# A change to a kernel

A Trainium2 kernel in raw Bass for eight cores. Each change is traced through the code before it is run; then its result is given, and at the end why.

## The reference

~~~python
import numpy as np
import jax
import jax.numpy as jnp
def _softmax(x, axis=-1):
    return jax.nn.softmax(x, axis=axis)
def _gelu(x):
    return jax.nn.gelu(x, approximate=True)
def _silu(x):
    return jax.nn.silu(x)
def _sigmoid(x):
    return jax.nn.sigmoid(x)
def _layernorm(x, axis=-1, eps=1e-5):
    m = jnp.mean(x, axis=axis, keepdims=True)
    v = jnp.var(x, axis=axis, keepdims=True)
    return (x - m) / jnp.sqrt(v + eps)
def _scatter_add(tgt, idx, src, axis=0):
    return tgt.at[idx].add(src)
def _segment_sum(src, seg, n):
    return jax.ops.segment_sum(src, seg, n)
kernel_name = 'mk_seq_postln_d1_jaxref_1024_d3841e'
def setup_inputs(seed: int = 0):
    np.random.seed(seed)
    _w = jnp.asarray
    def _L0_attn_setup():
        import jax, jax.numpy as jnp
        import numpy as np
        import math
        B, T, C = (2, 2048, 1024)
        H = 16
        D = C // H
        def alibi_slopes(n_heads):
            start = 2.0 ** (-2.0 ** (-(math.log2(n_heads) - 3)))
            return jnp.asarray([start * start ** i for i in range(n_heads)], dtype=jnp.float32)
        key = jax.random.key(seed)
        ks = jax.random.split(key, 6)
        x = jax.random.normal(ks[0], (B, T, C), dtype=jnp.float32)
        W_attn = jax.random.normal(ks[1], (C, 3 * C), dtype=jnp.float32) * 0.02
        b_attn = jnp.zeros((3 * C,), dtype=jnp.float32)
        W_proj = jax.random.normal(ks[2], (C, C), dtype=jnp.float32) * 0.02
        b_proj = jnp.zeros((C,), dtype=jnp.float32)
        temperature = jnp.ones((1,), dtype=jnp.float32) * 2.0
        return {'x': x, 'W_attn': W_attn, 'b_attn': b_attn, 'W_proj': W_proj, 'b_proj': b_proj, 'temperature': temperature}
    _L0_attn_in = _L0_attn_setup()
    def _L0_ffn_setup():
        import jax, jax.numpy as jnp
        import numpy as np
        D_IN, D_HID = (1024, 4096)
        def _ternary(key, shape):
            return jax.random.randint(key, shape, -1, 2).astype(jnp.float32)
        def _tlin(x, w, s):
            return jnp.einsum('bsi,oi->bso', x, w) * s
        key = jax.random.key(seed)
        ks = jax.random.split(key, 12)
        inv = lambda fan: 1.0 / np.sqrt(fan).astype(np.float32)
        return {'x': jax.random.normal(ks[0], (4, 2048, D_IN), dtype=jnp.float32), 'w1_w': _ternary(ks[1], (D_HID, D_IN)), 'w1_s': jax.random.uniform(ks[2], (D_HID,), dtype=jnp.float32) * inv(D_IN), 'w2_w': _ternary(ks[3], (D_HID, D_IN)), 'w2_s': jax.random.uniform(ks[4], (D_HID,), dtype=jnp.float32) * inv(D_IN), 'h1_w': _ternary(ks[5], (D_HID, D_HID)), 'h1_s': jax.random.uniform(ks[6], (D_HID,), dtype=jnp.float32) * inv(D_HID), 'h2_w': _ternary(ks[7], (D_HID, D_HID)), 'h2_s': jax.random.uniform(ks[8], (D_HID,), dtype=jnp.float32) * inv(D_HID), 'w3_w': _ternary(ks[9], (D_IN, D_HID)), 'w3_s': jax.random.uniform(ks[10], (D_IN,), dtype=jnp.float32) * inv(D_HID)}
    _L0_ffn_in = _L0_ffn_setup()
    _d = {
        "L0_attn_x": _L0_attn_in["x"],
        "L0_attn_W_attn": _L0_attn_in["W_attn"],
        "L0_attn_b_attn": _L0_attn_in["b_attn"],
        "L0_attn_W_proj": _L0_attn_in["W_proj"],
        "L0_attn_b_proj": _L0_attn_in["b_proj"],
        "L0_attn_temperature": _L0_attn_in["temperature"],
        "L0_ffn_w1_w": _L0_ffn_in["w1_w"],
        "L0_ffn_w1_s": _L0_ffn_in["w1_s"],
        "L0_ffn_w2_w": _L0_ffn_in["w2_w"],
        "L0_ffn_w2_s": _L0_ffn_in["w2_s"],
        "L0_ffn_h1_w": _L0_ffn_in["h1_w"],
        "L0_ffn_h1_s": _L0_ffn_in["h1_s"],
        "L0_ffn_h2_w": _L0_ffn_in["h2_w"],
        "L0_ffn_h2_s": _L0_ffn_in["h2_s"],
        "L0_ffn_w3_w": _L0_ffn_in["w3_w"],
        "L0_ffn_w3_s": _L0_ffn_in["w3_s"],
    }
    _x0 = _d["L0_attn_x"]
    _d["L0_attn_x"] = jax.random.normal(jax.random.fold_in(jax.random.key(seed), 1), (4, 4096, 1024), dtype=_x0.dtype)
    del _x0
    return _d
def reference(L0_attn_x, L0_attn_W_attn, L0_attn_b_attn, L0_attn_W_proj, L0_attn_b_proj, L0_attn_temperature, L0_ffn_w1_w, L0_ffn_w1_s, L0_ffn_w2_w, L0_ffn_w2_s, L0_ffn_h1_w, L0_ffn_h1_s, L0_ffn_h2_w, L0_ffn_h2_s, L0_ffn_w3_w, L0_ffn_w3_s):
    def _L0_attn_ref(x, W_attn, b_attn, W_proj, b_proj, temperature):
        import jax, jax.numpy as jnp
        import numpy as np
        import math
        B, T, C = (2, 2048, 1024)
        H = 16
        D = C // H
        def alibi_slopes(n_heads):
            start = 2.0 ** (-2.0 ** (-(math.log2(n_heads) - 3)))
            return jnp.asarray([start * start ** i for i in range(n_heads)], dtype=jnp.float32)
        Bc, Tc, Cc = x.shape
        qkv = x @ W_attn + b_attn
        q, k, v = jnp.split(qkv, 3, axis=-1)
        q = q.reshape(Bc, Tc, H, D)
        k = k.reshape(Bc, Tc, H, D)
        v = v.reshape(Bc, Tc, H, D)
        scale = 1.0 / math.sqrt(D)
        att = jnp.einsum('bqhd,bkhd->bhqk', q, k) * scale
        att = att / temperature
        pos = jnp.arange(Tc, dtype=jnp.float32)
        rel = pos[None, :] - pos[:, None]
        slopes = alibi_slopes(H)
        bias = slopes[:, None, None] * rel[None, :, :]
        causal = pos[None, :] <= pos[:, None]
        bias = jnp.where(causal[None, :, :], bias, -jnp.inf)
        att = att + bias[None, :, :, :]
        w = jax.nn.softmax(att, axis=-1)
        y = jnp.einsum('bhqk,bkhd->bqhd', w, v).reshape(Bc, Tc, Cc)
        return y @ W_proj + b_proj
    def _L0_ffn_ref(x, w1_w, w1_s, w2_w, w2_s, h1_w, h1_s, h2_w, h2_s, w3_w, w3_s):
        import jax, jax.numpy as jnp
        import numpy as np
        D_IN, D_HID = (1024, 4096)
        def _ternary(key, shape):
            return jax.random.randint(key, shape, -1, 2).astype(jnp.float32)
        def _tlin(x, w, s):
            return jnp.einsum('bsi,oi->bso', x, w) * s
        h = jax.nn.silu(_tlin(x, w1_w, w1_s)) * _tlin(x, w2_w, w2_s)
        h = jax.nn.gelu(_tlin(h, h1_w, h1_s), approximate=False)
        h = jax.nn.gelu(_tlin(h, h2_w, h2_s), approximate=False)
        return _tlin(h, w3_w, w3_s)
    x = L0_attn_x
    x = _layernorm(x + _L0_attn_ref(x, L0_attn_W_attn, L0_attn_b_attn, L0_attn_W_proj, L0_attn_b_proj, L0_attn_temperature), axis=-1)
    x = _layernorm(x + _L0_ffn_ref(x, L0_ffn_w1_w, L0_ffn_w1_s, L0_ffn_w2_w, L0_ffn_w2_s, L0_ffn_h1_w, L0_ffn_h1_s, L0_ffn_h2_w, L0_ffn_h2_s, L0_ffn_w3_w, L0_ffn_w3_s), axis=-1)
    return x
~~~

## The kernel

This version passes the check below. Parts that the changes do not touch are left out, as marked.

~~~python
import math
import contextlib
import numpy as np
import ml_dtypes
import concourse.bass as bass
import concourse.mybir as mybir
from concourse.bass_utils import run_bass_kernel_spmd
F32 = mybir.dt.float32
BF16 = mybir.dt.bfloat16
AX = mybir.AxisListType
ALU = mybir.AluOpType
ACT = mybir.ActivationFunctionType
bf16 = ml_dtypes.bfloat16
B, T, C, H, D, HID = 4, 4096, 1024, 16, 64, 4096
NT = 2048
SUBS = ([0, 3, 4, 7, 8, 11, 12, 15], [1, 2, 5, 6, 9, 10, 13, 14])
NEG = -1.0e30
NEG_ROW = -1.0e9
NSLOT = 4
NRING = 3
NPT = 4
DMA = 16
KB = 1024
KR = 72
BLOCKS = [("K", 0), ("K", 1), ("V", 0), ("V", 1), ("K", 2), ("V", 2), ("Q", 0), ("Q", 1), ("Q", 2),
          ("K", 3), ("V", 3), ("Q", 3)] + [(kind, j) for j in range(4, 8) for kind in "KV"]
KQ = [n for n, (kind, _) in enumerate(BLOCKS) if kind != "V"]
VB = [n for n, (kind, _) in enumerate(BLOCKS) if kind == "V"]
def _maxima_jobs():
    jobs = []
    for j in range(16):
        keys = list(range(j + 1)) + [16 + t for t in range(4 * (j // 4) + (2 if j % 4 < 2 else 4))]
        for ch in range((len(keys) + 7) // 8):
            part = keys[8 * ch:8 * ch + 8]
            pieces, i = [], 0
            while i < len(part):
                n = 1
                while i + n < len(part) and (i + n) % 4 and part[i + n] == part[i] + n:
                    n += 1
                tri = 128 * (i + n - 1) if part[i + n - 1] == j else None
                pieces.append((128 * i, part[i], n, tri))
                i += n
            jobs.append((j, ch, 128 * len(part), pieces))
    return jobs
def _score_items():
    items = []
    for J in range(4):
        a, o = 4 * J, 16 + 4 * J
        todo = [[(0, a, 0, 512, True)],
                [(0, a + 1, 128, 384, True)],
                [(0, a + 2, 256, 256, True), (256, o + 2, 256, 256, False)],
                [(0, a + 3, 384, 128, True), (128, o + 3, 256, 256, False)]]
        todo += [[(0, kt, 0, 512, False)] for kt in list(range(a)) + list(range(16, 16 + a))]
        todo += [[(0, o, 0, 512, False)], [(0, o + 1, 0, 512, False)]]
        items += [(J, i == 0, i == len(todo) - 1, p) for i, p in enumerate(todo)]
    return items
P1 = _maxima_jobs()
P2 = _score_items()
N1 = len(P1) + 1
N2 = len(P2)
P2END = [n for n in range(N2) if P2[n][2]]
def _jobs_at(i):
    done = [n for n in range(N1 - 1) if 3 * n // 2 == i]
    return done + ([N1 - 1] if i == N2 - 8 else [])
SEM_NAMES = [
    "bar", "cst", "bvl", "sbcr", "one",
    "a_mm", "a_kq", "a_vv", "stK0", "stK1",
    "mset", "p1mm", "p1mx", "mbf", "mdma",
    "p2mm", "ex", "pv", "yev", "rcp", "vw0", "vw1", "rs0", "rs1", "yw0", "yw1", "yw2", "wpl",
    "yt0", "yt1", "xo0", "xo1", "yn", "xbd", "pj", "za", "st", "ln", "lns", "x2d", "x2b", "tr", "fm",
    "xs0", "xs1", "xs2",
    "w3sl", "g1mm", "g2mm", "sil", "glu", "hmm", "gel", "w3mm", "sc3", "za2", "st2",
    "lnd", "lnds", "ob", "out0", "out1", "out2", "sx0", "sx1", "sx2",
] + [f"lx{j}" for j in range(8)] + [f"lw{n}" for n in range(6)] + [f"sl{i}" for i in range(NSLOT)] \
  + [f"wr{i}" for i in range(NRING)] + [f"wq{c}" for c in range(8)]
def _build():
    nc = bass.Bass("TRN2", target_bir_lowering=False)
    def inp(name, shape, dtype=F32):
        return nc.dram_tensor(name, list(shape), dtype, kind="ExternalInput")
    def scratch(name, shape, dtype):
        return nc.dram_tensor(name, list(shape), dtype, kind="Internal")
    xt = inp("xt", [8, 128, 8, 512])
    x_own = inp("x_own", [NT, C])
    wt = inp("wt", [6, 128, 8, 512])
    b_attn = inp("b_attn", [3 * C])
    wpt = inp("wpt", [128, 8, C])
    b_proj = inp("b_proj", [C])
    temp = inp("temperature", [1])
    w12t = inp("w12t", [16, 128, 4, 8, 128])
    h1t = inp("h1t", [32, 128, 32, 128])
    h2t = inp("h2t", [32, 128, 32, 128])
    w3t = inp("w3t", [8, 128, 4, C])
    w3s = inp("w3s", [C])
    scales_in = inp("scales_in", [128, 4, 32])
    bqk_in = inp("bqk_in", [128, 2, 8])
    ident = inp("ident", [128, 128], BF16)
    tri = inp("tri", [128, 2, 128], BF16)
    krows = inp("krows", [H, 8, T], BF16)
    qrows = inp("qrows", [8, NT], BF16)
    out_h = nc.dram_tensor("out", [NT, C], F32, kind="ExternalOutput")
# ... lines 101 to 103 left out
    vec_scr = scratch("vec_scr", [16, NT], F32)
    x2_scr = scratch("x2_scr", [NT, C], F32)
    ctx = contextlib.ExitStack()
    def at(name, shape, dtype, offset):
        return nc.alloc_sbuf_tensor_at(name, list(shape), dtype, offset=BASE + offset)
    BASE = 16896
    id_bf = at("id_bf", [128, 128], BF16, 0)
    tri_sb = at("tri_sb", [128, 2, 128], BF16, 256)
    scales = at("scales", [128, 4, 32], F32, 768)
    sbc = at("sbc", [128, 1], F32, 1280)
    tmp_bc = at("tmp_bc", [128, 2], F32, 1312)
    bq_f = at("bq_f", [128, 8], F32, 1344)
    bq_s = at("bq_s", [128, 8], F32, 1376)
    bk_sb = at("bk_sb", [128, 8], F32, 1408)
    Mcols = at("Mcols", [128, 16, 4], F32, 1440)
    Mbf = at("Mbf", [128, 16], BF16, 1696)
    Mst = at("Mst", [16, 128], BF16, 1728)
    rs = [at(f"rs{i}", [128, 4], F32, 1984 + 32 * i) for i in range(2)]
    rc = [at(f"rc{i}", [128, 4], F32, 2048 + 32 * i) for i in range(2)]
    lnst = at("lnst", [128, 2, 12], F32, 2112)
    lnmv = at("lnmv", [128, 2, 2], F32, 2208)
    lnw = at("lnw", [128, 6, 2], F32, 2240)
    lnq = at("lnq", [128, 24], F32, 2304)
    V_sb = at("V_sb", [128, 32, 16, 65], BF16, 3 * KB)
    x_fm = at("x_fm", [128, 8, T], BF16, 71 * KB)
    Wa = at("Wa", [128, 6, 8, 512], BF16, 135 * KB)
    kst = [at(f"kst{i}", [128, 8, 512], BF16, (183 + 8 * i) * KB) for i in range(2)]
    bv_bc = at("bv_bc", [128, C], F32, 199 * KB)
    Kh = [at(f"Kh{i}", [KR, T], BF16, (71 + 12 * i) * KB) for i in range(NSLOT)]
    Qh = [at(f"Qh{i}", [KR, NT], BF16, (79 + 12 * i) * KB) for i in range(NSLOT)]
    PT = [at(f"PT{i}", [128, 512], BF16, (119 + i) * KB) for i in range(NPT)]
    yst = [at(f"yst{i}", [65, 512], F32, (123 + 2 * i) * KB) for i in range(3)]
    Wp_sb = at("Wp_sb", [128, 8, C], BF16, 163 * KB)
    bproj = at("bproj", [128, C], F32, 179 * KB)
    yt = [at(f"yt{i}", [128, 8, 256], F32, (3 + 8 * i) * KB) for i in range(2)]
    rt = [at(f"rt{i}", [128, 8, 256], F32, (19 + 8 * i) * KB) for i in range(2)]
    y_n = [at(f"y_n{i}", [128, 8, 256], BF16, (35 + 4 * i) * KB) for i in range(2)]
    xb = [at(f"xb{i}", [128, 2, C], F32, (43 + 8 * i) * KB) for i in range(2)]
    zb = [at(f"z{i}", [128, 2, C], F32, (59 + 8 * i) * KB) for i in range(3)]
    x2bf = [at(f"x2bf{i}", [128, 2, C], BF16, (83 + 4 * i) * KB) for i in range(2)]
    a_buf = at("a_buf", [128, 32, 1024], BF16, 3 * KB)
    b_buf = at("b_buf", [128, 2, 32, 512], BF16, 67 * KB)
    x2f = at("x2f", [128, 2, 8, 1024], BF16, 131 * KB)
    x2r = [at(f"x2r{i}", [128, C], F32, (163 + 4 * i) * KB) for i in range(3)]
    silu_t = at("silu_t", [128, 2, 512], F32, 175 * KB)
    w3s_bc = at("w3s_bc", [128, C], F32, 179 * KB)
    wring = [at(f"wring{i}", [128, 32, 128], BF16, (183 + 8 * i) * KB) for i in range(NRING)]
    psum = ctx.enter_context(nc.psum_tensor("ps", [128, 4096], F32))
    psum_bf = psum.bitcast(BF16)
    def bank(i, p0=0, p1=128, off=0, n=512):
        return psum[p0:p1, 512 * i + off:512 * i + off + n]
    w3_early = [x2f[:, p].rearrange("q c m -> q (c m)") for p in range(2)]
    w3_late = b_buf.rearrange("q s c m -> q (s c m)")
    def w3_rows(p, c):
        where, at_ = (w3_early[p], c) if c < 8 else (w3_late, c - 8)
        return where[:, 1024 * at_:1024 * at_ + 1024]
    S = {nm: ctx.enter_context(nc.semaphore(nm)) for nm in SEM_NAMES}
    def meet(e, n, plain=False):
        (e.nop() if plain else e.drain()).then_inc(S["bar"], 1)
        e.wait_ge(S["bar"], 5 * n)
    def tensor_program(e):
        for n, (kind, j) in enumerate(BLOCKS):
            for r in range(8):
                g = 8 * n + r
                if n >= 1 and n - 1 in KQ:
                    e.wait_ge(S["a_kq"], 8 * KQ.index(n - 1) + r + 1)
                elif n >= 1:
                    e.wait_ge(S["a_vv"], 8 * VB.index(n - 1) + r + 1)
                for c in range(8):
                    if n == 0 and r == 0 and c % 4 == 0:
                        e.wait_ge(S["lx0"], DMA * (c // 4 + 1))
                        e.wait_ge(S["lw0"], DMA * (c // 4 + 1))
                    elif r == 0 and c == 0:
                        e.wait_ge(S[f"lx{j}"], DMA * (2 if j == 0 else 1))
                    if kind == "V":
                        if c == 0 and j == 0 and r < 2:
                            e.wait_ge(S[f"lw{2 + r}"], DMA)
                        mm = e.matmul(bank(r), x_fm[:, c, 512 * j + 128 * (r // 2):512 * j + 128 * (r // 2) + 128],
                                      Wa[:, 2 + r % 2, c, :], start=(c == 0), stop=(c == 7))
                    else:
                        m = (0 if kind == "K" else 4) + r // 4
                        if c == 0 and j == 0 and r % 4 == 0 and m > 0:
                            e.wait_ge(S[f"lw{m}"], DMA)
                        mm = e.matmul(bank(r), Wa[:, m, c, 128 * (r % 4):128 * (r % 4) + 128],
                                      x_fm[:, c, 512 * j:512 * j + 512], start=(c == 0), stop=(c == 7))
                mm.then_inc(S["a_mm"], 1)
        meet(e, 1)
        def maxima(h, i):
            Qs, Ks = Qh[h % NSLOT], Kh[h % NSLOT]
            jb = N1 * h + i
            b0 = 4 + 2 * (jb % 2)
            if i == 0:
                e.wait_ge(S[f"sl{h % NSLOT}"], 4 * DMA * (h // NSLOT + 1))
            if jb >= 2:
                e.wait_ge(S["p1mx"], jb - 1)
            if i < N1 - 1:
                j, _, _, pieces = P1[i]
                for off, kt, n, tr in pieces:
                    mm = e.matmul(psum[0:128, 512 * b0 + off:512 * b0 + off + 128 * n], Qs[0:KR, 128 * j:128 * j + 128],
                                  Ks[0:KR, 128 * kt:128 * (kt + n)], start=True, stop=tr is None)
                    if tr is not None:
                        mm = e.matmul(psum[0:128, 512 * b0 + tr:512 * b0 + tr + 128], id_bf[:], tri_sb[:, 0, :],
                                      start=False, stop=True)
            else:
                e.wait_ge(S["mbf"], h + 1)
                mm = e.transpose(psum_bf[0:16, 1024 * b0:1024 * b0 + 128], Mbf[:], id_bf[:])
            mm.then_inc(S["p1mm"], 1)
        def values(h, i):
            J, first, last, pieces = P2[i]
            idx = N2 * h + i
            e.wait_ge(S["ex"], idx + 1)
            if first and 4 * h + J >= 1:
                e.wait_ge(S["yev"], 4 * h + J)
            for n, (off, kt, q0, nq, _) in enumerate(pieces):
                mm = e.matmul(bank(3, p1=65, off=q0, n=nq), V_sb[:, kt, h, :],
                              PT[idx % NPT][:, off:off + nq],
                              start=first and n == 0, stop=last and n == len(pieces) - 1)
            mm.then_inc(S["pv"], 1)
        def scores(h, i):
            Qs, Ks = Qh[h % NSLOT], Kh[h % NSLOT]
            J, _, _, pieces = P2[i]
            idx = N2 * h + i
            if i == 0:
                e.wait_ge(S["mdma"], DMA * (h + 1))
            if idx >= 3:
                e.wait_ge(S["ex"], idx - 2)
            for off, kt, q0, nq, tr in pieces:
                mm = e.matmul(bank(idx % 3, off=off, n=nq), Ks[0:KR, 128 * kt:128 * kt + 128],
                              Qs[0:KR, 512 * J + q0:512 * J + q0 + nq], start=True, stop=not tr)
                if tr:
                    mm = e.matmul(bank(idx % 3, off=off, n=128), id_bf[:], tri_sb[:, 1, :],
                                  start=False, stop=True)
            mm.then_inc(S["p2mm"], 1)
        for i in range(N1):
            maxima(0, i)
        for h in range(H):
            for i in range(N2):
                scores(h, i)
                if h + 1 < H:
                    for n in _jobs_at(i):
                        maxima(h + 1, n)
                if i >= 2:
                    values(h, i - 2)
                elif h >= 1:
                    values(h - 1, N2 - 2 + i)
        values(H - 1, N2 - 2)
        values(H - 1, N2 - 1)
        meet(e, 2)
        e.wait_ge(S["wpl"], 2 * DMA)
        for g in range(10):
            if g < 8:
                e.wait_ge(S["yn"], g + 1)
                for tt in (2 * g, 2 * g + 1):
                    for nh in range(2):
                        if tt >= 3:
                            e.wait_ge(S["za"], 2 * (tt - 3) + nh + 1)
                        for c in range(8):
                            mm = e.matmul(bank(2 * (tt % 3) + nh), y_n[g % 2][:, c, 128 * (tt % 2):128 * (tt % 2) + 128],
                                          Wp_sb[:, c, 512 * nh:512 * nh + 512], start=(c == 0), stop=(c == 7))
                        mm.then_inc(S["pj"], 1)
            if g >= 2:
                for u in (2 * g - 4, 2 * g - 3):
                    e.wait_ge(S["x2b"], u + 1)
                    if u >= 2:
                        e.wait_ge(S["fm"], u - 1)
                    for c in range(8):
                        mm = e.transpose(psum_bf[0:128, 1024 * (6 + u % 2) + 128 * c:1024 * (6 + u % 2) + 128 * c + 128],
                                         x2bf[u // 2 % 2][:, u % 2, 128 * c:128 * c + 128], id_bf[:])
                    mm.then_inc(S["tr"], 1)
        meet(e, 3)
        for p in range(2):
            for o in range(32):
                n = 80 * p + o // 2
                if o % 2 == 0:
                    e.wait_ge(S[f"wr{n % NRING}"], DMA * (n // NRING + 1))
                for ts_ in range(2):
# ... lines 280 to 285 left out
                    for c in range(8):
                        mm = e.matmul(bank(b0), wring[n % NRING][:, 16 * (o % 2) + c, :],
                                      x2f[:, p, c, 512 * ts_:512 * ts_ + 512],
                                      start=(c == 0), stop=(c == 7))
                    mm.then_inc(S["g1mm"], 1)
                    if k % 64 >= 4:
                        e.wait_ge(S["glu"], k - 3)
                    for c in range(8):
                        mm = e.matmul(bank(b0 + 1), wring[n % NRING][:, 16 * (o % 2) + 8 + c, :],
                                      x2f[:, p, c, 512 * ts_:512 * ts_ + 512],
                                      start=(c == 0), stop=(c == 7))
                    mm.then_inc(S["g2mm"], 1)
            for li in range(2):
                for o in range(32):
# ... lines 300 to 302 left out
                    for ts_ in range(2):
# ... lines 304 to 306 left out
                        elif k % 2 == 0:
                            e.wait_ge(S["sil"], 64 * (p + 1) - 3 + (k % 128) // 2)
                        else:
                            e.wait_ge(S["glu"], 64 * (p + 1) - 3 + (k % 128) // 2)
                        for c in range(32):
                            if o == 0 and li == 0:
                                e.wait_ge(S["glu"], 2 * (32 * p + c) + ts_ + 1)
                            elif o == 0:
                                e.wait_ge(S["gel"], 2 * (64 * p + c) + ts_ + 1)
                            src = (a_buf[:, c, 512 * ts_:512 * ts_ + 512] if li == 0
                                   else b_buf[:, ts_, c, :])
                            mm = e.matmul(bank(k % 8), wring[n % NRING][:, c, :], src,
                                          start=(c == 0), stop=(c == 31))
                        mm.then_inc(S["hmm"], 1)
            for c in range(32):
                if c % 4 == 0:
                    e.wait_ge(S[f"wq{c // 4}"], DMA * (p + 1))
                e.wait_ge(S["gel"], 2 * (64 * p + 32 + c) + 2)
                for q in range(4):
                    for nh in range(2):
                        if c == 0:
                            e.wait_ge(S["gel"], 128 * (p + 1) - 7 + 2 * q + nh)
                        mm = e.matmul(bank(2 * q + nh), a_buf[:, c, 128 * q:128 * q + 128],
                                      w3_rows(p, c)[:, 512 * nh:512 * nh + 512],
                                      start=(c == 0), stop=(c == 31))
                    if c == 31:
                        mm.then_inc(S["w3mm"], 1)
            for q in range(4):
                e.wait_ge(S["za2"], 2 * (8 * p + q) + 2)
                for nh in range(2):
                    for c in range(32):
                        mm = e.matmul(bank(2 * q + nh), a_buf[:, c, 512 + 128 * q:512 + 128 * q + 128],
                                      w3_rows(p, c)[:, 512 * nh:512 * nh + 512],
                                      start=(c == 0), stop=(c == 31))
                mm.then_inc(S["w3mm"], 1)
    def vector_program(e):
        e.wait_ge(S["cst"], 6 * DMA)
# ... lines 344 to 350 left out
        e.wait_ge(S["bvl"], DMA)
        for i, n in enumerate(VB):
            for r in range(8):
                e.wait_ge(S["a_mm"], 8 * n + r + 1)
                e.tensor_tensor(V_sb[:, 4 * i + r // 2, 8 * (r % 2):8 * (r % 2) + 8, 0:64],
                                bank(r).rearrange("p (h c) -> p h c", c=64),
                                bv_bc[:, 512 * (r % 2):512 * (r % 2) + 512], ALU.add).then_inc(S["a_vv"], 1)
        e.wait_ge(S["one"], 1)
        meet(e, 1)
        def row_max(h, i):
            jb = N1 * h + i
            b0 = 4 + 2 * (jb % 2)
            e.wait_ge(S["p1mm"], jb + 1)
            if i < N1 - 1:
                j, ch, width, _ = P1[i]
                if i == 0 and h >= 1:
                    e.wait_ge(S["mbf"], h)
                elif i == 0:
                    e.wait_ge(S["mset"], 1)
                e.reduce_max(Mcols[:, j, ch:ch + 1], psum[0:128, 512 * b0:512 * b0 + width],
                             axis=AX.X).then_inc(S["p1mx"], 1)
                if i == N1 - 2:
                    e.wait_ge(S["p1mx"], jb + 1)
                    if h >= 1:
                        e.wait_ge(S["p1mm"], N1 * h)
                    e.reduce_max(Mbf[:], Mcols[:], axis=AX.X).then_inc(S["mbf"], 1)
            else:
                if h >= 1:
                    e.wait_ge(S["mdma"], DMA * h)
                e.tensor_copy(Mst[:], psum_bf[0:16, 1024 * b0:1024 * b0 + 128]).then_inc(S["p1mx"], 1)
        def recip(n):
            e.wait_ge(S[f"rs{n % 2}"], DMA * (n // 2 + 1))
            if n >= 2:
                e.wait_ge(S[f"vw{n % 2}"], DMA * (n // 2))
            e.reciprocal(rc[n % 2][:], rs[n % 2][:]).then_inc(S["rcp"], 1)
        for i in range(N1):
            row_max(0, i)
        for h in range(H):
            for i in range(N2):
                if i == 9 and h >= 1:
                    recip(4 * h - 1)
                for J in range(3):
                    if i == P2END[J] + 10:
                        recip(4 * h + J)
                if h + 1 < H:
                    for n in _jobs_at(i):
                        row_max(h + 1, n)
        recip(4 * H - 1)
        meet(e, 2)
        for g in range(8):
            zg = zb[g % 3]
            e.wait_ge(S["xbd"], g + 1)
            if g >= 3:
                e.wait_ge(S[f"xs{g % 3}"], DMA * (g // 3))
                e.wait_ge(S["x2b"], 2 * (g - 3) + 2)
            for t in range(2):
                for nh in range(2):
                    q = 4 * g + 2 * t + nh
                    e.wait_ge(S["pj"], q + 1)
                    e.tensor_tensor(zg[:, t, 512 * nh:512 * nh + 512], bank(2 * ((2 * g + t) % 3) + nh),
                                    xb[g % 2][:, t, 512 * nh:512 * nh + 512], ALU.add).then_inc(S["za"], 1)
                for nh in range(2):
                    q = 4 * g + 2 * t + nh
                    e.wait_ge(S["za"], q + 1)
                    e.bn_stats(lnst[:, t, 6 * nh:6 * nh + 6], zg[:, t, 512 * nh:512 * nh + 512]).then_inc(S["st"], 1)
            for t in range(2):
                e.wait_ge(S["st"], 4 * g + 2 * t + 2)
                e.bn_aggr(lnmv[:, t, :], lnst[:, t, :]).then_inc(S["ln"], 1)
            n0 = 8 * g
            e.wait_ge(S["ln"], n0 + 2)
            e.tensor_scalar_add(lnw[:, 0, :], lnmv[:, :, 1], 1e-5).then_inc(S["ln"], 1)
            e.wait_ge(S["ln"], n0 + 3)
            e.reciprocal(lnw[:, 1, :], lnw[:, 0, :]).then_inc(S["ln"], 1)
            e.wait_ge(S["lns"], g + 1)
# ... lines 425 to 436 left out
        for p in range(2):
            for o in range(32):
                for ts_ in range(2):
                    k = 2 * (32 * p + o) + ts_
                    e.wait_ge(S["g2mm"], k + 1)
                    e.wait_ge(S["sil"], k + 1)
                    e.scalar_tensor_tensor(a_buf[:, o, 512 * ts_:512 * ts_ + 512], bank(2 * (k % 4) + 1),
                                           scales[:, 1, o:o + 1], silu_t[:, ts_, :],
                                           ALU.mult, ALU.mult).then_inc(S["glu"], 1)
            if p == 0:
                e.wait_ge(S["w3sl"], DMA)
            for q8 in range(8):
# ... lines 449 to 452 left out
                for nh in range(2):
                    sl_ = slice(512 * nh, 512 * nh + 512)
                    e.scalar_tensor_tensor(silu_t[:, nh, :], bank(2 * (q8 % 4) + nh), 1.0, w3s_bc[:, sl_],
                                           ALU.mult, ALU.mult).then_inc(S["za2"], 1)
                for nh in range(2):
# ... lines 458 to 478 left out
                e.wait_ge(S["lnd"], 7 * tt + 7)
                e.tensor_scalar(z[:], z[:], lnq[:, 12:13], lnq[:, 20:21],
                                ALU.subtract, ALU.mult).then_inc(S["ob"], 1)
    def scalar_program(e):
        e.wait_ge(S["sbcr"], 3)
        for i, n in enumerate(KQ):
            if i >= 2:
                e.wait_ge(S[f"stK{i % 2}"], DMA * (i // 2))
            for r in range(8):
                e.wait_ge(S["a_mm"], 8 * n + r + 1)
                if BLOCKS[n][0] == "K":
                    e.activation(kst[i % 2][:, r, :], bank(r), ACT.Identity,
                                 bias=bk_sb[:, r:r + 1], scale=1.0).then_inc(S["a_kq"], 1)
                else:
                    e.activation(kst[i % 2][:, r, :], bank(r), ACT.Identity,
                                 bias=bq_s[:, r:r + 1], scale=sbc[:, 0:1]).then_inc(S["a_kq"], 1)
        meet(e, 1)
        def y_out(n):
            e.wait_ge(S["pv"], N2 * (n // 4) + P2END[n % 4] + 1)
            if n >= 3:
                e.wait_ge(S[f"yw{n % 3}"], DMA * (n // 3))
                e.wait_ge(S["rcp"], n - 2)
            e.copy(yst[n % 3][:], bank(3, p1=65)).then_inc(S["yev"], 1)
        for h in range(H):
            for i in range(N2):
                idx = N2 * h + i
                width = sum(p[3] for p in P2[i][3])
                e.wait_ge(S["p2mm"], idx + 1)
                if idx >= NPT:
                    e.wait_ge(S["pv"], idx - NPT + 1)
                e.activation(PT[idx % NPT][:, 0:width], bank(idx % 3, n=width), ACT.Exp).then_inc(S["ex"], 1)
                if i == 1 and h >= 1:
                    y_out(4 * h - 1)
                for J in range(3):
                    if i == P2END[J] + 2:
                        y_out(4 * h + J)
        y_out(4 * H - 1)
        meet(e, 2)
        for g in range(10):
            if g < 8:
                e.wait_ge(S["ln"], 8 * g + 4)
                e.activation(lnw[:, 2, :], lnw[:, 1, :], ACT.Sqrt).then_inc(S["lns"], 1)
                for t in range(2):
                    u = 2 * g + t
                    e.wait_ge(S["x2d"], u + 1)
                    if g >= 2:
                        e.wait_ge(S["tr"], u - 3)
                    e.copy(x2bf[g % 2][:, t, :], zb[g % 3][:, t, :]).then_inc(S["x2b"], 1)
            if g >= 2:
                for u in (2 * g - 4, 2 * g - 3):
                    e.wait_ge(S["tr"], u + 1)
                    e.copy(x2f[:, u // 8, :, 128 * (u % 8):128 * (u % 8) + 128],
                           psum_bf[0:128, 1024 * (6 + u % 2):1024 * (7 + u % 2)]
                           .rearrange("p (c m) -> p c m", m=128)).then_inc(S["fm"], 1)
        meet(e, 3)
        for p in range(2):
            for o in range(32):
                for ts_ in range(2):
                    k = 2 * (32 * p + o) + ts_
                    e.wait_ge(S["g1mm"], k + 1)
                    if k >= 2:
                        e.wait_ge(S["glu"], k - 1)
                    if o == 0 and p == 1:
                        e.wait_ge(S["sc3"], 16)
                    e.activation(silu_t[:, ts_, :], bank(2 * (k % 4)), ACT.Silu,
                                 scale=scales[:, 0, o:o + 1]).then_inc(S["sil"], 1)
            for li in range(2):
                for o in range(32):
                    q = 32 * (2 * p + li) + o
                    for ts_ in range(2):
                        k = 2 * q + ts_
                        e.wait_ge(S["hmm"], k + 1)
                        dst = b_buf[:, ts_, o, :] if li == 0 else a_buf[:, o, 512 * ts_:512 * ts_ + 512]
                        e.activation(dst, bank(k % 8), ACT.Gelu,
                                     scale=scales[:, 2 + li, o:o + 1]).then_inc(S["gel"], 1)
            for q8 in range(8):
# ... lines 555 to 557 left out
    def gpsimd_program(e):
        def load_x(j, c0=0, c1=8):
            e.dma_start(out=x_fm[:, c0:c1, 512 * j:512 * j + 512], in_=xt[j, :, c0:c1, :]).then_inc(S[f"lx{j}"], DMA)
        def load_w(m, c0=0, c1=8):
            e.dma_start(out=Wa[:, m, c0:c1, :], in_=wt[m, :, c0:c1, :]).then_inc(S[f"lw{m}"], DMA)
        for c0 in (0, 4):
            if c0:
                e.wait_ge(S["lx0"], DMA)
                e.wait_ge(S["lw0"], DMA)
            load_x(0, c0, c0 + 4)
            load_w(0, c0, c0 + 4)
        load_w(1)
        load_x(1)
        load_w(2)
        load_w(3)
        load_x(2)
        load_w(4)
        load_w(5)
        for j in range(3, 8):
            load_x(j)
        meet(e, 1)
        def load_head(h):
            s = h % NSLOT
            if h >= NSLOT:
                e.wait_ge(S["p2mm"], N2 * (h - NSLOT + 1))
            rows = slice(64 * (h % 2), 64 * (h % 2) + 64)
            e.dma_start(out=Kh[s][0:64, :], in_=K_scr[h // 2, rows, :]).then_inc(S[f"sl{s}"], DMA)
            e.dma_start(out=Qh[s][0:64, :], in_=Q_scr[h // 2, rows, :]).then_inc(S[f"sl{s}"], DMA)
            e.dma_start(out=Kh[s][64:KR, :], in_=krows[h]).then_inc(S[f"sl{s}"], DMA)
            e.dma_start(out=Qh[s][64:KR, :], in_=qrows[:]).then_inc(S[f"sl{s}"], DMA)
        for h in range(NSLOT):
            load_head(h)
        e.dma_start(out=Wp_sb[:], in_=wpt[:]).then_inc(S["wpl"], DMA)
        e.dma_start(out=bproj[:], in_=b_proj[None, :].broadcast_to([128, C])).then_inc(S["wpl"], DMA)
        for h in range(NSLOT, H):
            load_head(h)
        meet(e, 2)
        e.wait_ge(S["wpl"], 2 * DMA)
        for g in range(8):
            e.wait_ge(S[f"yt{g % 2}"], 3 * DMA * (g // 2 + 1))
            if g >= 2:
                e.wait_ge(S["pj"], 4 * (g - 2) + 4)
            e.tensor_tensor(y_n[g % 2][:], yt[g % 2][:], rt[g % 2][:], ALU.mult).then_inc(S["yn"], 1)
            e.wait_ge(S[f"xo{g % 2}"], DMA * (g // 2 + 1))
            for t in range(2):
                ins = e.tensor_tensor(xb[g % 2][:, t, :], xb[g % 2][:, t, :], bproj[:], ALU.add)
            ins.then_inc(S["xbd"], 1)
        def ring_free(n):
            p, m = divmod(n, 80)
            if m < 16:
                e.wait_ge(S["g2mm"], 2 * (32 * p + 2 * m + 2))
            else:
                e.wait_ge(S["hmm"], 2 * (64 * p + m - 15))
        for n in range(NRING):
            e.dma_start(out=wring[n][:], in_=w12t[n].rearrange("q a c m -> q (a c) m")).then_inc(S[f"wr{n}"], DMA)
        meet(e, 3)
        for p in range(2):
            for m in range(80):
                n = 80 * p + m
                if n < NRING:
                    continue
                ring_free(n - NRING)
                src = w12t[m] if m < 16 else (h1t[m - 16] if m < 48 else h2t[m - 48])
                if m < 16:
                    src = src.rearrange("q a c m -> q (a c) m")
                e.dma_start(out=wring[n % NRING][:], in_=src).then_inc(S[f"wr{n % NRING}"], DMA)
                if m in (40, 44):
# ... lines 625 to 627 left out
            for c4 in range(2, 8):
                e.wait_ge(S["hmm"], 128 * (p + 1) - (1 if c4 < 6 else 0))
                e.dma_start(out=w3_late[:, 4096 * (c4 - 2):4096 * (c4 - 2) + 4096],
                            in_=w3t[c4].rearrange("q c m -> q (c m)")).then_inc(S[f"wq{c4}"], DMA)
    def sync_program(e):
# ... lines 633 to 635 left out
        e.dma_start(out=bk_sb[:], in_=bqk_in[:, 1, :]).then_inc(S["cst"], DMA)
        e.dma_start(out=id_bf[:], in_=ident[:]).then_inc(S["cst"], DMA)
        e.dma_start(out=tri_sb[:], in_=tri[:]).then_inc(S["cst"], DMA)
        e.dma_start(out=bv_bc[:], in_=b_attn[None, 2 * C:3 * C].broadcast_to([128, C])).then_inc(S["bvl"], DMA)
        for i, n in enumerate(KQ):
            kind, j = BLOCKS[n]
            e.wait_ge(S["a_kq"], 8 * i + 8)
            dst = (K_scr if kind == "K" else Q_scr)[:, :, 512 * j:512 * j + 512]
            e.dma_start(out=dst.rearrange("o p m -> p o m"), in_=kst[i % 2][:]).then_inc(S[f"stK{i % 2}"], DMA)
        for i in range(2):
            e.wait_ge(S[f"stK{i}"], DMA * (len(KQ) // 2))
        meet(e, 1, plain=True)
        def y_store(n):
            h, J = divmod(n, 4)
            cols = slice(512 * J, 512 * J + 512)
            e.wait_ge(S["yev"], n + 1)
            e.dma_start(out=y_scr[h // 2, 64 * (h % 2):64 * (h % 2) + 64, cols],
                        in_=yst[n % 3][0:64, :]).then_inc(S[f"yw{n % 3}"], DMA)
            if n >= 2:
                e.wait_ge(S["rcp"], n - 1)
            e.dma_start(out=rs[n % 2][:], in_=yst[n % 3][64:65, :])\
                .then_inc(S[f"rs{n % 2}"], DMA)
        def r_store(n):
            h, J = divmod(n, 4)
            e.wait_ge(S["rcp"], n + 1)
            e.dma_start(out=vec_scr[h, 512 * J:512 * J + 512].rearrange("(p m) -> p m", m=4),
                        in_=rc[n % 2][:]).then_inc(S[f"vw{n % 2}"], DMA)
        def m_row(h):
            e.wait_ge(S["p1mx"], N1 * h + N1)
            e.dma_start(out=Qh[h % NSLOT][64:65, :],
                        in_=Mst[:]).then_inc(S["mdma"], DMA)
        m_row(0)
# ... lines 668 to 682 left out
        for i in range(3):
            e.wait_ge(S[f"yw{i}"], DMA * ((4 * H + 2 - i) // 3))
        meet(e, 2, plain=True)
        def load_y(g):
            sem = S[f"yt{g % 2}"]
            cols = slice(256 * g, 256 * g + 256)
            e.dma_start(out=yt[g % 2][:], in_=y_scr[:, :, cols].rearrange("c p m -> p c m")).then_inc(sem, DMA)
            for hh in range(2):
                e.dma_start(out=rt[g % 2][64 * hh:64 * hh + 64],
                            in_=vec_scr[None, hh:H:2, cols].broadcast_to([64, 8, 256])).then_inc(sem, DMA)
            e.dma_start(out=xb[g % 2][:], in_=x_own[cols, :].rearrange("(t p) m -> p t m", p=128)).then_inc(S[f"xo{g % 2}"], DMA)
# ... lines 694 to 707 left out
        for i in range(3):
            e.wait_ge(S[f"xs{i}"], DMA * ((10 - i) // 3))
        meet(e, 3, plain=True)
        e.dma_start(out=w3s_bc[:], in_=w3s[None, :].broadcast_to([128, C])).then_inc(S["w3sl"], DMA)
        for tt in range(3):
# ... lines 713 to 732 left out
_SLOPES = [_slope0 * _slope0 ** i for i in range(H)]
def _bias_parts(pos):
    out = np.zeros((H, 3, len(pos)), dtype=bf16)
    for h in range(H):
        r = _SLOPES[h] * pos.astype(np.float64)
        for i in range(3):
            out[h, i] = r.astype(np.float32).astype(bf16)
            r = r - out[h, i].astype(np.float64)
    return out
def _rank_rows(half):
    pos = np.concatenate([256 * g + np.arange(256) for s in (half, 1 - half) for g in SUBS[s]])
    kr = np.zeros((H, 8, T), dtype=bf16)
    qr = np.zeros((8, NT), dtype=bf16)
    kr[:, 0] = bf16(-1.0)
    kr[:, 1:4] = _bias_parts(pos)
    qr[1:4] = bf16(1.0)
    for J in range(4):
        b = 2 * J + half
        kr[:, 4 + J, NT + 256 * b:NT + 256 * b + 256] = bf16(1.0)
        qr[4 + J, 256 * b:256 * b + 256] = bf16(NEG_ROW)
    return kr, qr
def _triangles():
    row, col = np.arange(128)[:, None], np.arange(128)[None, :]
    return np.ascontiguousarray(np.stack([np.where(col > row, NEG, 0.0),
                                          np.where(row > col, NEG, 0.0)], axis=1)).astype(bf16)
def _tiles(w):
    n, m = w.shape
    return np.ascontiguousarray(w.reshape(n // 128, 128, m // 128, 128).transpose(0, 3, 2, 1))
def _tiles_w12(w1, w2):
    both = np.stack([_tiles(w1), _tiles(w2)], axis=1)
    return np.ascontiguousarray(both.reshape(16, 4, 128, 8, 128).transpose(0, 2, 1, 3, 4))
_NC = None
def kernel(L0_attn_x, L0_attn_W_attn, L0_attn_b_attn, L0_attn_W_proj,
# ... lines 766 to 769 left out
    if _NC is None:
        _NC = _build()
# ... lines 772 to 808 left out
    for c in range(8):
        b, half = c // 2, c % 2
        subs = SUBS[half]
        co = res.results[c]["out"]
        for idx, g in enumerate(subs):
            out[b, 256 * g:256 * g + 256, :] = co[256 * idx:256 * idx + 256, :]
    return out
~~~

## The check

Each version is built for the chip and then run in the instruction-level simulator with its race detector on. The run must end, and the outputs must be finite and agree with the reference within bounds. A version can fail by a data race, a semaphore race, a deadlock, NaN or inf, wrong values, a read of memory that it has not written, or a refusal by the build. The simulator fills memory that was never written with NaN and refuses most reads of bytes that still belong to an earlier tile.

## Change 1, to the kernel above

~~~diff
--- before.py
+++ after.py
@@ -18,7 +18,7 @@
 NEG_ROW = -1.0e9
 NSLOT = 4
 NRING = 3
-NPT = 4
+NPT = 6
 DMA = 16
 KB = 1024
 KR = 72
@@ -59,6 +59,7 @@
 N1 = len(P1) + 1
 N2 = len(P2)
 P2END = [n for n in range(N2) if P2[n][2]]
+P2TRI = [n for n in range(N2) if P2[n][3][0][4]]
 def _jobs_at(i):
     done = [n for n in range(N1 - 1) if 3 * n // 2 == i]
     return done + ([N1 - 1] if i == N2 - 8 else [])
@@ -66,7 +67,7 @@
     "bar", "cst", "bvl", "sbcr", "one",
     "a_mm", "a_kq", "a_vv", "stK0", "stK1",
     "mset", "p1mm", "p1mx", "mbf", "mdma",
-    "p2mm", "ex", "pv", "yev", "rcp", "vw0", "vw1", "rs0", "rs1", "yw0", "yw1", "yw2", "wpl",
+    "p2mm", "ex", "tz", "pv", "yev", "rcp", "vw0", "vw1", "rs0", "rs1", "yw0", "yw1", "yw2", "wpl",
     "yt0", "yt1", "xo0", "xo1", "yn", "xbd", "pj", "za", "st", "ln", "lns", "x2d", "x2b", "tr", "fm",
     "xs0", "xs1", "xs2",
     "w3sl", "g1mm", "g2mm", "sil", "glu", "hmm", "gel", "w3mm", "sc3", "za2", "st2",
@@ -132,7 +133,7 @@
     Kh = [at(f"Kh{i}", [KR, T], BF16, (71 + 12 * i) * KB) for i in range(NSLOT)]
     Qh = [at(f"Qh{i}", [KR, NT], BF16, (79 + 12 * i) * KB) for i in range(NSLOT)]
     PT = [at(f"PT{i}", [128, 512], BF16, (119 + i) * KB) for i in range(NPT)]
-    yst = [at(f"yst{i}", [65, 512], F32, (123 + 2 * i) * KB) for i in range(3)]
+    yst = [at(f"yst{i}", [65, 512], F32, (125 + 2 * i) * KB) for i in range(3)]
     Wp_sb = at("Wp_sb", [128, 8, C], BF16, 163 * KB)
     bproj = at("bproj", [128, C], F32, 179 * KB)
     yt = [at(f"yt{i}", [128, 8, 256], F32, (3 + 8 * i) * KB) for i in range(2)]
@@ -211,7 +212,10 @@
         def values(h, i):
             J, first, last, pieces = P2[i]
             idx = N2 * h + i
-            e.wait_ge(S["ex"], idx + 1)
+            if i in P2TRI:
+                e.wait_ge(S["tz"], len(P2TRI) * h + P2TRI.index(i) + 1)
+            else:
+                e.wait_ge(S["ex"], idx + 1)
             if first and 4 * h + J >= 1:
                 e.wait_ge(S["yev"], 4 * h + J)
             for n, (off, kt, q0, nq, _) in enumerate(pieces):
@@ -227,12 +231,9 @@
                 e.wait_ge(S["mdma"], DMA * (h + 1))
             if idx >= 3:
                 e.wait_ge(S["ex"], idx - 2)
-            for off, kt, q0, nq, tr in pieces:
+            for off, kt, q0, nq, _ in pieces:
                 mm = e.matmul(bank(idx % 3, off=off, n=nq), Ks[0:KR, 128 * kt:128 * kt + 128],
-                              Qs[0:KR, 512 * J + q0:512 * J + q0 + nq], start=True, stop=not tr)
-                if tr:
-                    mm = e.matmul(bank(idx % 3, off=off, n=128), id_bf[:], tri_sb[:, 1, :],
-                                  start=False, stop=True)
+                              Qs[0:KR, 512 * J + q0:512 * J + q0 + nq], start=True, stop=True)
             mm.then_inc(S["p2mm"], 1)
         for i in range(N1):
             maxima(0, i)
@@ -242,10 +243,11 @@
                 if h + 1 < H:
                     for n in _jobs_at(i):
                         maxima(h + 1, n)
-                if i >= 2:
-                    values(h, i - 2)
+                if i >= 3:
+                    values(h, i - 3)
                 elif h >= 1:
-                    values(h - 1, N2 - 2 + i)
+                    values(h - 1, N2 - 3 + i)
+        values(H - 1, N2 - 3)
         values(H - 1, N2 - 2)
         values(H - 1, N2 - 1)
         meet(e, 2)
@@ -387,10 +389,10 @@
             row_max(0, i)
         for h in range(H):
             for i in range(N2):
-                if i == 9 and h >= 1:
+                if i == 10 and h >= 1:
                     recip(4 * h - 1)
                 for J in range(3):
-                    if i == P2END[J] + 10:
+                    if i == P2END[J] + 11:
                         recip(4 * h + J)
                 if h + 1 < H:
                     for n in _jobs_at(i):
@@ -507,10 +509,10 @@
                 if idx >= NPT:
                     e.wait_ge(S["pv"], idx - NPT + 1)
                 e.activation(PT[idx % NPT][:, 0:width], bank(idx % 3, n=width), ACT.Exp).then_inc(S["ex"], 1)
-                if i == 1 and h >= 1:
+                if i == 2 and h >= 1:
                     y_out(4 * h - 1)
                 for J in range(3):
-                    if i == P2END[J] + 2:
+                    if i == P2END[J] + 3:
                         y_out(4 * h + J)
         y_out(4 * H - 1)
         meet(e, 2)
@@ -589,8 +591,14 @@
             load_head(h)
         e.dma_start(out=Wp_sb[:], in_=wpt[:]).then_inc(S["wpl"], DMA)
         e.dma_start(out=bproj[:], in_=b_proj[None, :].broadcast_to([128, C])).then_inc(S["wpl"], DMA)
-        for h in range(NSLOT, H):
-            load_head(h)
+        for h in range(H):
+            for n, i in enumerate(P2TRI):
+                if n == 4 and h >= 1 and h + 3 < H:
+                    load_head(h + 3)
+                idx = N2 * h + i
+                e.wait_ge(S["ex"], idx + 1)
+                e.affine_select(PT[idx % NPT][:, 0:128], PT[idx % NPT][:, 0:128], [[1, 128]], ALU.is_ge, 0.0,
+                                base=0, channel_multiplier=-1).then_inc(S["tz"], 1)
         meet(e, 2)
         e.wait_ge(S["wpl"], 2 * DMA)
         for g in range(8):
~~~

### Trace

1. The diff, hunk by hunk.
 - `NPT` goes from 4 to 6, so `PT0..PT5` occupy 119 to 125 KB.
 - `P2TRI` lists the items whose first piece has the triangle flag.
 - Semaphore `tz` is added.
 - `yst` moves from 123 KB to 125 KB, three buffers of 2 KB.
 - `values` waits on `tz` for diagonal items, else on `ex`.
 - `scores` loses the second matmul, which added `tri_sb[:, 1, :]`.
 - `values` lags scores by 3 items instead of 2, and three are flushed at the end.
 - `recip` points move by one (10 and +11), and `y_out` points by one (2 and +3).
 - GpSimd interleaves `load_head(h + 3)` with `affine_select` on `PT[idx % NPT][:, 0:128]`, incrementing `tz`.

2. Space. `PT5` ends at 125 KB and `yst` runs from 125 to 131 KB. `Kh3` and `Qh3` lie at 107 to 119 KB, and `Wp_sb` starts at 163 KB. `x_fm` (71 to 135 KB) is last read before `meet(e, 1)`; `x2f` at 131 KB is used after `meet(e, 2)`. No overlap arises.

3. Item lists. Group J has 4 diagonal items, 8J full items and 2 tail items: 6, 14, 22 and 30, so `N2` = 72 and `P2END` = [5, 19, 41, 71]. `P2TRI` is [0..3, 6..9, 20..23, 42..45], 16 entries. In each of them piece 0 has `off` 0 and its first 128 columns are the diagonal block: q0 = 0, 128, 256, 384 against key tile a + 0..3. Columns 0:128 are therefore the right ones, including where a second piece starts at 128 or 256.

4. Is the mask direction right? `tri_sb[:, 1, :]` held `np.where(row > col, NEG, 0.0)`: partition is key, column is query. The new call keeps an element where column − partition ≥ 0 and fills 0.0 elsewhere. This is the same triangle. Operands are bf16 in SBUF, which GpSimd may access; in place, each core works on its own 16 partitions.

5. Is PT ordered among three engines? Exp at idx increments `ex` to idx+1; GpSimd waits `ex` ≥ idx+1, then raises `tz`. For h=0, i=0 `values` waits `tz` ≥ 1; for h=1, i=6 it waits 16+4+1 = 21, the 21st select; the last, h=15, i=45, waits 256, the total. The reuse by Exp at idx waits `pv` ≥ idx−5, so item idx−6 has been consumed, and that matmul had itself waited for the select. Closed.

6. Does the lag of 3 stall? `scores` at idx needs `ex` ≥ idx−2. At h=0, i=3 it needs Exp of item 0, then `values(0, 0)` needs `tz` 1. Exp at idx 6 needs `pv` 1, already issued. At J=0's end, `values(0, 5)` follows `scores(0, 8)`, and ACT reaches `y_out(0)` after Exp 8, waiting `pv` 6. `values(0, 6)` follows `scores(0, 9)`, which needs only `ex` 7, and waits `yev` 1. Across heads, `values(h−1, 71)` is issued at i=2, where ACT calls `y_out(4h − 1)`. The final flush covers items 69, 70, 71. No cycle appears among these queues. Sync's store loop has left-out lines (668 to 682) and is not judged.

7. Does GpSimd block itself? `load_head(h + 3)` at n=4 of head h waits `p2mm` ≥ 72·h, all scores of head h−1. Tensor reaches that without any select beyond head h's first. For h=1 it loads head 4, for h=12 head 15; 4..15 are all loaded. Tensor first needs head h+3 in `maxima` during head h+2, later. The slot's old keys and queries are read by scores of head h−1, which the wait covers.

8. PSUM. Each scores piece is now a lone `start=True, stop=True` matmul. A two-piece item starts twice in one bank; the second clears bits, not data, and nothing accumulates after it, as the Trainium skill states for `first_mm`. Banks and waits are unchanged.

9. What does Exp now see? The removed matmul made masked logits about −1e30, so Exp gave 0. Now Exp reads the raw logit for key rows later than the query. Question: how large can that be? The key rows carry slope·position and row 0 carries −1 against the row maximum `Mbf`. That maximum still excludes later keys, since `maxima` keeps `tri_sb[:, 0, :]`.

10. Numbers for head 0. The slope is 2^(−2^(−1)) = 0.7071. Positions in a 128 tile are consecutive, because `_rank_rows` builds them from blocks of 256. For query column 0 and key row 127 the bias exceeds the query's own by 127 · 0.7071 = 89.8. The content score has q and k entries of standard deviation about 0.64, so q·k is about 3.3, and after 1/8 and temperature 2 about 0.2. The exponent is near 89.8 plus or minus a few tenths. Float32 exp overflows above 88.72.

11. Could the maximum hide this? `Mbf` is bf16. At positions of a few thousand the maximum reaches 1448 to 2896, where bf16 spacing is 8 or 16, so rounding moves the exponent by up to 4 or 8 either way. Where it rounds down, exponents exceed 93 and many pairs overflow; near position 0 the rounding is small and 89.8 stands. With 16 diagonal tiles in head 0 per core, some element overflows with any plausible data. The first diagonal item of head 0 on a core whose first block is 0 already holds one. The Trainium skill gives exp of +Inf as +Inf and does not say how a finite overflow ends, but a value above 88.72 has no finite float32 result, nor a bf16 one.

12. Does the select repair it? If `affine_select` chooses rather than multiplies, it replaces these elements with 0.0 before `values` reads them, so the output itself would be finite and right. The infinity nevertheless stands in `PT` as the output of the `ACT.Exp` instruction and as the input of the select. The version before kept every Exp result finite.

13. Weighing. Ordering, slots, triangle, counts and space all close. The one finding is arithmetic and independent of schedule: Exp before masking overflows in head 0. The forecast is that an infinity turns up on the way at that activation; the remaining doubt is whether the run objects to an infinity that is overwritten before any matmul uses it, in which case the version passes.

Verdict before the run: it produces NaN or inf (chance of passing: 27 in 100).

### Result

The version produced NaN or inf.

~~~text
NonfiniteError: dt.float32@ps_set:[[4096, 128], [1, 512]]_acted has 3 nonfinite elements, 0.00457763671875%
~~~

## Trying a fix

Steps 9 to 11 found it. The 3 nonfinite elements of 128 by 512 fit item 0 of head 0: excesses 89.8 once and 89.1 twice, both above 88.72. One repair is to lower every exponent before `ACT.Exp`; raising `Mst` does, and cancels against the row sum.

~~~diff
--- before.py
+++ after.py
@@ -380,5 +380,5 @@
                 if h >= 1:
                     e.wait_ge(S["mdma"], DMA * h)
-                e.tensor_copy(Mst[:], psum_bf[0:16, 1024 * b0:1024 * b0 + 128]).then_inc(S["p1mx"], 1)
+                e.tensor_scalar_add(Mst[:], psum_bf[0:16, 1024 * b0:1024 * b0 + 128], 32.0).then_inc(S["p1mx"], 1)
         def recip(n):
             e.wait_ge(S[f"rs{n % 2}"], DMA * (n // 2 + 1))
~~~

With 32 added, head 0's masked exponents peak near 60, and under 80 after both bf16 roundings of the maximum. The kept maximum stays above about -46, so the sum and its reciprocal remain normal in float32. Select, counts, space and waits are untouched. Remaining risks are the bf16 PSUM operand of `tensor_scalar_add` and an order in the left-out store loop that the first fault hid; both look small. Chance of passing: 85 in 100.

The patched version passed the check.

The run bears out the overflow and, now that it reaches the end, the selects, the lag of 3 and the `tz` waits too; the patched version was not run on a chip. The patch cures the fault and keeps the whole change. It gives up range at the low end, since every weight before division is e^-32 of what it was and the small ones underflow sooner. The constant 32.0 was sized for this slope and tile width, and a larger slope or a wider tile needs it computed again.

## Why change 1 failed

The message itself supplies the deciding rule: the activation's own result must be finite, whatever a later instruction does to it. `affine_select` runs after `ACT.Exp`, so it cannot meet that rule.

Before the change the triangle matmul in `scores` protected these elements: it added `NEG` = -1.0e30 and Exp gave 0.

On a chip the effect is unclear, not run. The Trainium skill's page on activation tables gives a saturation cubic at large inputs but not its value, and the select should overwrite those elements.

The trace in hindsight. Step 10 decided it, with step 9 supplying that the maximum still excludes later keys. Step 13's doubt is settled: the run does object to an infinity that a later select would overwrite.

Step 12 left open whether `affine_select` replaces elements or multiplies them. The patched version passes with finite inputs to the select, which either reading would allow, so that stays open. Step 6 left the partly unprinted store loop unjudged; the patched version ran through it with the new lag and no deadlock or race was reported.

Step 11's "exceed 93" is too broad: from 89.8 that needs the maximum to round down by more than about 3.2, and a smaller rounding gives less. The same rounding matters to the patch, which must leave room for it on both sides of the shift. Step 11's account of a finite overflow is also incomplete: an input at or above the function's high threshold takes the high saturation cubic.

To carry over. When a causal mask moves from before an exponential to after it, compute how far the largest masked logit stands above the subtracted maximum, here the bias slope times (tile width minus one), plus the difference in content scores and the rounding of the maximum. Compare that with float32's exp limit, because a maximum taken over the kept keys alone does not bound a masked one.
